# A change to a kernel

A Trainium2 kernel in Tile. Each change is traced through the code before it is run; then its result is given, and at the end why.

## The inputs

From the reference program:

~~~python
kernel_name = 'mk_adj_resnorm_d1_adj_512_9267eb'
def setup_inputs(seed: int = 0):
    np.random.seed(seed)
    _w = jnp.asarray
    def _rec_inputs():
        import jax
        import jax.numpy as jnp
        _gk = jax.random.key(seed)
        x = -0.0002928 + 1 * jax.random.normal(jax.random.fold_in(_gk, 1), (16, 1024, 512), jnp.float32)
        _w = (1.0 + jnp.arange(1024, dtype=jnp.float32)) ** -0.5
        _w = _w / _w.mean()
        _pij = jnp.clip(0.00390625 * _w[:, None] * _w[None, :], 0.0, 1.0)
        _a = jax.random.uniform(jax.random.fold_in(_gk, 2), (1024, 1024)) < _pij
        _af = _a.astype(jnp.float32)
        adj = _af
        return x, adj
    x, adj = _rec_inputs()
    def _L0_gnn_setup():
        import jax, jax.numpy as jnp
        import numpy as np
        B, N, D, H = (4, 2048, 512, 8)
        HD = D // H
        key = jax.random.key(seed)
        ks = jax.random.split(key, 10)
        x = jax.random.normal(ks[0], (B, N, D), dtype=jnp.float32)
        adj = (jax.random.uniform(ks[1], (N, N)) < 0.1).astype(jnp.float32)
        s = 1.0 / np.sqrt(D)
        Wq = jax.random.normal(ks[2], (D, D), dtype=jnp.float32) * s
        Wk = jax.random.normal(ks[3], (D, D), dtype=jnp.float32) * s
        Wv = jax.random.normal(ks[4], (D, D), dtype=jnp.float32) * s
        Wo = jax.random.normal(ks[5], (D, D), dtype=jnp.float32) * s
        bq = jnp.zeros((D,), jnp.float32)
        bk = jnp.zeros((D,), jnp.float32)
        bv = jnp.zeros((D,), jnp.float32)
        bo = jnp.zeros((D,), jnp.float32)
        return {'x': x, 'adj': adj, 'Wq': Wq, 'bq': bq, 'Wk': Wk, 'bk': bk, 'Wv': Wv, 'bv': bv, 'Wo': Wo, 'bo': bo}
    _L0_gnn_all = _L0_gnn_setup()
    _L0_gnn_in = {k: v for k, v in _L0_gnn_all.items() if k in ('Wq', 'bq', 'Wk', 'bk', 'Wv', 'bv', 'Wo', 'bo', )}
    del _L0_gnn_all
    return {
        "x": x,
        "adj": adj,
        "L0_gnn_Wq": _L0_gnn_in["Wq"],
        "L0_gnn_bq": _L0_gnn_in["bq"],
        "L0_gnn_Wk": _L0_gnn_in["Wk"],
        "L0_gnn_bk": _L0_gnn_in["bk"],
        "L0_gnn_Wv": _L0_gnn_in["Wv"],
        "L0_gnn_bv": _L0_gnn_in["bv"],
        "L0_gnn_Wo": _L0_gnn_in["Wo"],
        "L0_gnn_bo": _L0_gnn_in["bo"],
    }
~~~

## The kernel

This version passes the check below.

~~~python
from contextlib import ExitStack
import concourse.bass as bass
import concourse.tile as tile
from concourse import mybir
from concourse.bass import ds, ts
from concourse.masks import make_identity
from concourse._compat import with_exitstack
F32 = mybir.dt.float32
BF16 = mybir.dt.bfloat16
I32 = mybir.dt.int32
AF = mybir.ActivationFunctionType
OP = mybir.AluOpType
AX = mybir.AxisListType
HEADS = 8
EPS = 1e-5
NEG = 1e9
LIMIT = 28.0
OWN = (7, 3, 3, 1, 1, 2, 2, 2)
BLOCKS = (5, 2, 1, 2, 2, 1, 1, 1)
DEGREE = (80, 16, 16, 16, 16, 16, 16, 16)
AHEAD = 8
KG_BUFS, QG_BUFS, QT_BUFS, PV_BUFS = 8, 4, 3, 5
NO_ROW = 65536.0
LAZY = 2
ROWS = 3
EARLY = 10
LEAD_IN = 34
EDGES_FROM = (-33, -20, -16, -12, -8, -4, 1, 6)
PRODUCT = 0.86
SUM = 0.87
TRANSPOSE = 0.44
LEAD_SHARE = 3.45
P = 128
def tile_general(tc, ident, W, wk, wv, bias_qk, bo_bc, x, adj, out):
    nc = tc.nc
    B, N, D = x.shape
    HD = D // HEADS
    NPAIR = D // P
    NT = N // P
    HALF = N // 2
    scale = 1.0 / HD ** 0.5
    with tc.tile_pool(name="gwork", bufs=1) as work, tc.tile_pool(name="gsmall", bufs=2) as small, \
            tc.tile_pool(name="gpsum", bufs=1, space=bass.MemoryType.PSUM) as psum:
        W = dict(W)
        for name, w in (("k", wk), ("v", wv)):
            W[name] = work.tile([P, NPAIR, D], F32, name=f"g_w{name}")
            nc.sync.dma_start(W[name], w.rearrange("(c p) e -> p c e", p=P))
        neg_half = work.tile([P, 1], F32, name="g_neg_half")
        nc.gpsimd.memset(neg_half, -0.5)
        with tc.For_i(0, B, 1) as b:
            xs = work.tile([P, NT, D], F32, name="g_x")
            nc.sync.dma_start(xs, x[ds(b, 1), :, :].rearrange("o (t p) d -> p (o t) d", p=P))
            xT = work.tile([P, NPAIR, N], F32, name="g_xT")
            for c in range(NPAIR):
                p = psum.tile([P, 2, HALF], F32, tag="g_big", name=f"g_pxT_{c}", bufs=3)
                for t in range(NT):
                    nc.tensor.transpose(p[:, t // 4, ts(t % 4, P)], xs[:, t, ts(c, P)], ident)
                nc.vector.tensor_copy(xT[:, c, :], p.rearrange("p a n -> p (a n)"))
            v = work.tile([P, NT, D], F32, name="g_v")
            for t in range(NT):
                p = psum.tile([P, 2, HALF], F32, tag="g_big", name=f"g_pv_{t}", bufs=3)
                for c in range(NPAIR):
                    nc.tensor.matmul(p[:, 0, :], xT[:, c, ts(t, P)], W["v"][:, c, :], start=(c == 0), stop=(c == NPAIR - 1))
                nc.scalar.copy(v[:, t, :], p[:, 0, :])
            oT = work.tile([P, NPAIR, N], F32, name="g_oT")
            for hp in range(NPAIR):
                qk = []
                for i, name in enumerate("qk"):
                    p = psum.tile([P, 2, HALF], F32, tag="g_big", name=f"g_p{name}_{hp}", bufs=3)
                    for c in range(NPAIR):
                        for n in range(2):
                            nc.tensor.matmul(
                                p[:, n, :], W[name][:, c, ts(hp, P)], xT[:, c, ts(n, HALF)],
                                start=(c == 0), stop=(c == NPAIR - 1),
                            )
                    s = work.tile([P, N], F32, tag=f"g_{name}T", name=f"g_{name}T_{hp}")
                    k = i * NPAIR + hp
                    nc.vector.tensor_scalar(
                        s, p.rearrange("p a n -> p (a n)"), bias_qk[:, k:k + 1], scale if i == 0 else 1.0,
                        op0=OP.add, op1=OP.mult,
                    )
                    qk.append(s)
                q, k = qk
                for qt in range(NT):
                    m = work.tile([P, N], F32, tag="g_m", name=f"g_m_{hp}_{qt}", bufs=2)
                    nc.sync.dma_start(m, adj[ds(qt * P, P), :])
                    nc.gpsimd.tensor_scalar(m, m, -1.0, NEG, op0=OP.add, op1=OP.mult)
                    av = psum.tile([P, P], F32, tag="g_av", name=f"g_av_{hp}_{qt}")
                    for h in range(2):
                        sc = psum.tile([P, 2, HALF], F32, tag="g_big", name=f"g_sc_{hp}_{qt}_{h}", bufs=3)
                        for n in range(2):
                            nc.tensor.matmul(
                                sc[:, n, :], q[ts(h, HD), ts(qt, P)], k[ts(h, HD), ts(n, HALF)], start=True, stop=True
                            )
                        e = work.tile([P, N], F32, tag="g_e", name=f"g_e_{hp}_{qt}_{h}", bufs=2)
                        st = small.tile([P, 3], F32, name="g_st")
                        nc.vector.tensor_tensor_reduce(
                            out=e, in0=sc.rearrange("p a n -> p (a n)"), in1=m,
                            scale=-1.0, scalar=3.0e38, op0=OP.add, op1=OP.min, accum_out=st[:, 0:1],
                        )
                        nc.scalar.activation(e, e, AF.Exp, bias=st[:, 0:1], scale=-1.0, accum_out=st[:, 1:2])
                        nc.vector.reciprocal(st[:, 2:3], st[:, 1:2])
                        nc.vector.tensor_scalar(e, e, st[:, 2:3], None, op0=OP.mult)
                        pt = psum.tile([P, 2, HALF], F32, tag="g_big", name=f"g_pt_{hp}_{qt}_{h}", bufs=3)
                        for t in range(NT):
                            nc.tensor.transpose(pt[:, t // 4, ts(t % 4, P)], e[:, ts(t, P)], ident)
                        eT = work.tile([P, NT, P], F32, tag="g_eT", name=f"g_eT_{hp}_{qt}_{h}", bufs=2)
                        nc.scalar.copy(eT.rearrange("p t q -> p (t q)"), pt.rearrange("p a n -> p (a n)"))
                        for t in range(NT):
                            nc.tensor.matmul(
                                av[ts(h, HD), :], v[:, t, ds(hp * P + h * HD, HD)], eT[:, t, :],
                                start=(t == 0), stop=(t == NT - 1),
                            )
                    nc.vector.tensor_copy(oT[:, hp, ts(qt, P)], av)
            for t in range(NT):
                p = psum.tile([P, 2, HALF], F32, tag="g_big", name=f"g_po_{t}", bufs=3)
                for c in range(NPAIR):
                    nc.tensor.matmul(p[:, 0, :], oT[:, c, ts(t, P)], W["o"][:, c, :], start=(c == 0), stop=(c == NPAIR - 1))
                y = xs[:, t, :]
                nc.vector.tensor_tensor(y, p[:, 0, :], y, op=OP.add)
                nc.vector.tensor_tensor(y, y, bo_bc, op=OP.add)
                stats = small.tile([P, nc.vector.BN_STATS_DIM], F32, name="g_stats")
                mv = small.tile([P, nc.vector.BN_AGGR_DIM], F32, name="g_mv")
                nc.vector.bn_stats(stats, y)
                nc.vector.bn_aggr(mv, stats)
                rstd = small.tile([P, 1], F32, name="g_rstd")
                nc.vector.tensor_scalar(rstd, mv[:, 1:2], EPS, None, op0=OP.add)
                nc.gpsimd.tensor_tensor(rstd, rstd, neg_half, op=OP.pow)
                nc.vector.tensor_scalar(y, y, mv[:, 0:1], rstd, op0=OP.subtract, op1=OP.mult)
            nc.sync.dma_start(out[ds(b, 1), :, :].rearrange("o (t p) d -> p (o t) d", p=P), xs)
@with_exitstack
def kernel_body(
    ctx: ExitStack,
    tc: tile.TileContext,
    x: bass.AP,
    adj: bass.AP,
    wq: bass.AP,
    bq: bass.AP,
    wk: bass.AP,
    bk: bass.AP,
    wv: bass.AP,
    bv: bass.AP,
    wo: bass.AP,
    bo: bass.AP,
    out: bass.AP,
):
    nc = tc.nc
    B, N, D = x.shape
    HD = D // HEADS
    NPAIR = D // P
    NT = N // P
    HALF = N // 2
    HD2 = D // 2
    scale = 1.0 / HD ** 0.5
    assert N == 1024 and D == 512 and HD == 64 and max(BLOCKS) <= NT
    NS = sum(BLOCKS)
    NB = NS + sum(OWN)
    first = [sum(BLOCKS[:t]) for t in range(NT)]
    own = [sum(OWN[:t]) for t in range(NT)]
    const = ctx.enter_context(tc.tile_pool(name="const", bufs=1))
    ident = const.tile([P, P], F32, name="ident")
    make_identity(nc, ident)
    W = {}
    for name in "qo":
        W[name] = const.tile([P, NPAIR, D], F32, name=f"w{name}")
    bias_qk = const.tile([P, 2 * NPAIR], F32, name="bias_qk")
    bo_bc = const.tile([P, D], F32, name="bo_bc")
    flag = const.tile([1, 1], I32, name="flag")
    def broadcast(t, v):
        nc.scalar.dma_start(t, bass.AP(tensor=v.tensor, offset=v.offset, ap=[[0, P], [1, D]]))
    def load_w(t, w):
        nc.scalar.dma_start(t, w.rearrange("(c p) e -> p c e", p=P))
    with ExitStack() as main:
        one = main.enter_context(tc.tile_pool(name="one", bufs=1))
        work = main.enter_context(tc.tile_pool(name="work", bufs=1))
        small = main.enter_context(tc.tile_pool(name="small", bufs=4))
        psum = main.enter_context(tc.tile_pool(name="psum", bufs=1, space=bass.MemoryType.PSUM))
        dram = main.enter_context(tc.tile_pool(name="dram", bufs=1, space=bass.MemoryType.DRAM))
        def fill_psum(name):
            return psum.tile([P, HALF], F32, tag="fill", name=name, bufs=4)
        neg_half = one.tile([P, 1], F32, name="neg_half")
        nc.gpsimd.memset(neg_half, -0.5)
        neg_one = one.tile([P, 1], F32, name="neg_one")
        nc.gpsimd.memset(neg_one, -1.0)
        mean = one.tile([P, 1], F32, name="mean")
        nc.gpsimd.memset(mean, 1.0 / N)
        place = one.tile([P, N], F32, name="place")
        nc.gpsimd.iota(place, pattern=[[1, N]], base=1, channel_multiplier=0, allow_small_or_imprecise_dtypes=True)
        placed = one.tile([P, max(BLOCKS)], F32, name="placed")
        nc.gpsimd.iota(placed, pattern=[[P, max(BLOCKS)]], base=1, channel_multiplier=1, allow_small_or_imprecise_dtypes=True)
        query = one.tile([P, NT], F32, name="query")
        nc.gpsimd.iota(query, pattern=[[P, NT]], base=0, channel_multiplier=1, allow_small_or_imprecise_dtypes=True)
        before = one.tile([P, P], F32, name="before")
        bq_bc = one.tile([P, D], F32, name="bq_bc")
        bk_norm = one.tile([P, 1], F32, name="bk_norm")
        B11, B21, B22, T1, T2, T3, T4 = (
            one.tile([P, 2, D], F32, name=name) for name in ("b11", "b21", "b22", "t1", "t2", "t3", "t4")
        )
        B12 = [None]
        sums = one.tile([P, NS, P], F32, name="sums")
        key_row = one.tile([P, NB], I32, name="key_row")
        query_row = one.tile([P, NS], I32, name="query_row")
        absent = one.tile([P, NB - NS], F32, name="absent")
        check = one.tile([P, 2 * NT], F32, name="check")
        gmax = one.tile([P, 2 * B], F32, name="gmax")
        kv_rows = [dram.tile([N + 1, 2 * D], F32, name=f"kv_rows_{i}") for i in range(ROWS)]
        q_rows = [dram.tile([N, D], F32, name=f"q_rows_{i}") for i in range(ROWS)]
        zero = work.tile([1, D], F32, tag="q", name="zero", bufs=2)
        nc.gpsimd.memset(zero, 0.0)
        bias_rows = one.tile([2 * NPAIR, P], F32, name="bias_rows")
        bv_rows = one.tile([NPAIR, P], F32, name="bv_rows")
        def loads():
            load_w(W["q"], wq)
            broadcast(bq_bc, bq)
            nc.vector.tensor_scalar(bq_bc, bq_bc, scale, None, op0=OP.mult)
            yield
            B12[0] = work.tile([P, 2, D], F32, tag="kv", name="b12", bufs=5)
            load_w(B11, wk[0:HD2, :])
            load_w(B21, wk[HD2:D, :])
            load_w(B12[0], wv[0:HD2, :])
            load_w(B22, wv[HD2:D, :])
            for _ in range(3):
                yield
            load_w(W["o"], wo)
            for i in range(ROWS):
                nc.scalar.dma_start(kv_rows[i][N:N + 1, 0:D], zero)
            nc.vector.tensor_scalar(before, place[:, 0:P], -1.0, query[:, 0:1], op0=OP.add, op1=OP.is_gt)
            yield
            nc.vector.tensor_tensor(T1, B12[0], B11, op=OP.subtract)
            yield
            nc.vector.tensor_tensor(T2, B22, T1, op=OP.subtract)
            yield
            nc.vector.tensor_tensor(T3, B22, B12[0], op=OP.subtract)
            nc.vector.tensor_tensor(T4, B21, T2, op=OP.subtract)
            yield
            broadcast(bo_bc, bo)
            nc.scalar.dma_start(bias_rows[0:NPAIR, :], bq.rearrange("(c p) -> c p", p=P))
            nc.scalar.dma_start(bias_rows[NPAIR:, :], bk.rearrange("(c p) -> c p", p=P))
            nc.scalar.dma_start(bv_rows, bv.rearrange("(c p) -> c p", p=P))
        def bias_setup():
            bk_bc = work.tile([P, D], F32, tag="y", name="bk_bc", bufs=4)
            broadcast(bk_bc, bk)
            yield
            n8 = small.tile([P, HEADS], F32, name="bk_norms")
            nc.vector.tensor_tensor(bk_bc, bk_bc, bk_bc, op=OP.mult)
            nc.vector.tensor_reduce(n8, bk_bc.rearrange("p (h d) -> p h d", d=HD), axis=AX.X, op=OP.add)
            nc.vector.tensor_reduce(bk_norm, n8, axis=AX.X, op=OP.max)
            yield
            pb = fill_psum("pb")
            nc.tensor.transpose(pb[:, 0:2 * NPAIR], bias_rows, ident[:2 * NPAIR, :2 * NPAIR])
            nc.tensor.transpose(pb[:, 2 * NPAIR:3 * NPAIR], bv_rows, ident[:NPAIR, :NPAIR])
            yield
            nc.vector.tensor_copy(bias_qk, pb[:, 0:2 * NPAIR])
            bv_col = one.tile([P, NPAIR], F32, name="bv_col")
            nc.vector.tensor_copy(bv_col, pb[:, 2 * NPAIR:3 * NPAIR])
            bvb = work.tile([P, NPAIR, P], F32, tag="y", name="bvb", bufs=4)
            nc.vector.tensor_copy(bvb, bv_col[:, :, None].to_broadcast([P, NPAIR, P]))
            yield
            pb = fill_psum("pb3")
            for c in range(NPAIR):
                nc.tensor.matmul(pb, bvb[:, c, :], W["o"][:, c, :], start=(c == 0), stop=(c == NPAIR - 1))
            yield
            nc.vector.tensor_tensor(bo_bc, pb, bo_bc, op=OP.add)
        now, plan, rest, urgent = [0], {}, {}, []
        def later(k, fn):
            plan.setdefault(now[0] + k, []).append(fn)
        def later_last(k, fn):
            rest.setdefault(now[0] + k, []).append(fn)
        def edges(t):
            nb, J, K = BLOCKS[t], DEGREE[t], OWN[t]
            a = work.tile([P, N], F32, tag="kv", name=f"a_{t}", bufs=5)
            nc.sync.dma_start(a, adj[ds(t * P, P), :])
            for _ in range(3):
                yield
            v = work.tile([P, N], F32, tag="kv", name=f"codes_{t}", bufs=5)
            nc.gpsimd.tensor_tensor(v, a, place[:, 0:N], op=OP.mult)
            st = small.tile([P, 4], F32, name="est")
            deg, end, lim, off = (st[:, i:i + 1] for i in range(4))
            kl = small.tile([P, J + 2], F32, tag=f"kl{J}", name=f"kl_{t}", bufs=2)
            kr = small.tile([P, max(OWN)], F32, tag="kr", name=f"kr_{t}", bufs=2)
            yield
            nc.scalar.activation(a, a, AF.Copy, accum_out=deg)
            nc.scalar.activation(a, a, AF.Square, bias=neg_one, scale=2.0)
            nc.scalar.activation(a, a, AF.Square, bias=neg_one, accum_out=check[:, t:t + 1])
            yield
            for r in range(J // 8):
                nc.vector.max(out=kl[:, ts(r, 8)], in_=v)
                if r < J // 8 - 1:
                    nc.vector.scalar_tensor_tensor(
                        v, v, kl[:, r * 8 + 7:r * 8 + 8], v, op0=OP.is_lt, op1=OP.mult
                    )
                    yield
            nc.vector.tensor_scalar(off, kl[:, 0:1], 0.0, N + 1.0, op0=OP.is_le, op1=OP.mult)
            nc.vector.tensor_tensor(kl[:, 0:1], kl[:, 0:1], off, op=OP.add)
            rows, missing = kr[:, 0:K], absent[:, own[t]:own[t] + K]
            nc.vector.tensor_scalar(rows, kl[:, 0:K], -1.0, float(N), op0=OP.add, op1=OP.min)
            nc.vector.tensor_scalar(missing, rows, 0.0, None, op0=OP.is_lt)
            yield
            nc.vector.scalar_tensor_tensor(
                key_row[:, NS + own[t]:NS + own[t] + K], missing, NO_ROW, rows, op0=OP.mult, op1=OP.max
            )
            nc.vector.tensor_scalar(missing, missing, -NEG, None, op0=OP.mult)
            nc.vector.tensor_scalar(deg, deg, -float(K), 0.0, op0=OP.add, op1=OP.max)
            yield
            po = fill_psum(f"poff_{t}")
            nc.tensor.matmul(po[:, 0:1], before, deg, start=True, stop=True)
            yield
            nc.vector.tensor_copy(off, po[:, 0:1])
            nc.vector.tensor_scalar(kl[:, J:J + 1], po[:, 0:1], -float(K), None, op0=OP.add)
            nc.vector.tensor_copy(kl[:, J + 1:J + 2], query[:, t:t + 1])
            nc.vector.tensor_tensor(end, off, deg, op=OP.add)
            nc.vector.tensor_scalar(lim, end, -float(nb * P), 0.0, op0=OP.add, op1=OP.max)
            nc.vector.scalar_tensor_tensor(
                check[:, NT + t:NT + t + 1], deg, float(K - J), lim, op0=OP.add, op1=OP.max
            )
            of = work.tile([P, max(BLOCKS) * P], F32, tag="of", name=f"of_{t}", bufs=1)
            o, span = of[:, 0:nb * P], place[:, 0:nb * P]
            nc.vector.tensor_scalar(o, span, off, None, op0=OP.is_gt)
            nc.vector.scalar_tensor_tensor(o, span, end, o, op0=OP.is_le, op1=OP.mult)
            yield
            step = min(nb, HALF // (J + 2))
            assert step * J <= D
            for i0 in range(0, nb, step):
                n = min(step, nb - i0)
                g0 = first[t] + i0
                pg = fill_psum(f"pe_{t}_{i0}")
                g = pg[:, 0:n * (J + 2)].rearrange("p (n j) -> p n j", n=n)
                for i in range(n):
                    nc.tensor.matmul(g[:, i, :], of[:, ts(i0 + i, P)], kl, start=True, stop=True)
                yield
                e = small.tile([P, 2, n], F32, tag=f"ee{n}", name=f"ee_{t}_{i0}", bufs=2)
                m = work.tile([P, D], F32, tag="qk", name=f"em_{t}_{i0}", bufs=2)[:, 0:n * J].rearrange("p (n j) -> p n j", n=n)
                nc.vector.tensor_tensor(e[:, 0, :], placed[:, i0:i0 + n], g[:, :, J], op=OP.subtract)
                nc.vector.tensor_tensor(
                    m, place[:, None, 0:J].to_broadcast([P, n, J]), e[:, 0, :, None].to_broadcast([P, n, J]),
                    op=OP.is_equal,
                )
                nc.vector.tensor_tensor(m, g[:, :, 0:J], m, op=OP.mult)
                nc.vector.tensor_reduce(e[:, 1, :], m, axis=AX.X, op=OP.add)
                nc.vector.tensor_scalar(e[:, 1, :], e[:, 1, :], -1.0, None, op0=OP.add)
                nc.vector.tensor_scalar(e[:, 0, :], e[:, 1, :], 0.0, NO_ROW, op0=OP.is_lt, op1=OP.mult)
                nc.vector.tensor_tensor(key_row[:, g0:g0 + n], e[:, 1, :], e[:, 0, :], op=OP.max)
                nc.vector.tensor_copy(query_row[:, g0:g0 + n], g[:, :, J + 1])
            for i0 in range(0, nb, 4):
                n = min(4, nb - i0)
                pt = fill_psum(f"pof_{t}_{i0}")
                for i in range(n):
                    nc.tensor.transpose(pt[:, ts(i, P)], of[:, ts(i0 + i, P)], ident)
                yield
                nc.scalar.copy(
                    sums[:, first[t] + i0:first[t] + i0 + n, :], pt[:, 0:n * P].rearrange("p (n q) -> p n q", n=n)
                )
        X, XT, SX, KV, VSUM, NRM, Y, OT, PS = {}, {}, {}, {}, {}, {}, {}, {}, {}
        set_up = {}
        def load_x(b, t):
            if b < B:
                X[b, t] = work.tile([P, D], F32, tag="x", name=f"x_{b}_{t}", bufs=3)
                nc.sync.dma_start(X[b, t], x[b, ds(t * P, P), :])
        def transpose_x(b, t):
            def pe():
                xs = X.pop((b, t))
                p = fill_psum(f"pxT_{b}_{t}")
                for c in range(NPAIR):
                    nc.tensor.transpose(p[:, ts(c, P)], xs[:, ts(c, P)], ident)
                def out():
                    XT[b, t] = work.tile([P, D], F32, tag="xT", name=f"xT_{b}_{t}", bufs=4)
                    nc.scalar.copy(XT[b, t], p)
                    n = b * NT + t + 3
                    load_x(n // NT, n % NT)
                    if t % 2 and (b, t) != (0, 1):
                        later(1, combine)
                def combine():
                    s = [work.tile([P, HD2], F32, tag=f"s{i}", name=f"s{i}_{b}_{t}", bufs=1 + i // 4) for i in (1, 2, 3, 4)]
                    x0, x1 = XT[b, t - 1], XT[b, t]
                    nc.vector.tensor_tensor(s[0], x1[:, 0:HD2], x1[:, HD2:D], op=OP.add)
                    nc.vector.tensor_tensor(s[2], x0[:, 0:HD2], x1[:, 0:HD2], op=OP.subtract)
                    nc.vector.tensor_tensor(s[1], s[0], x0[:, 0:HD2], op=OP.subtract)
                    nc.vector.tensor_tensor(s[3], x0[:, HD2:D], s[1], op=OP.subtract)
                    SX[b, t // 2] = s
                later(1, out)
            return [(TRANSPOSE, pe, None)]
        def product(name, lhs, w, out):
            def unit(c):
                if c == 0:
                    PS[name] = fill_psum(name)
                p = PS[name]
                nc.tensor.matmul(p, lhs()[:, ts(c, P)], w[:, c, :], start=(c == 0), stop=(c == NPAIR - 1))
                if c == NPAIR - 1:
                    del PS[name]
                    later(1, lambda: out(p))
            return [(PRODUCT, lambda c=c: unit(c), None) for c in range(NPAIR)]
        def norm(b, t, i, s):
            if t == 0 and i == 0:
                NRM[b] = work.tile([P, 2, NT, HEADS], F32, tag="nrm", name=f"nrm_{b}", bufs=2)
            for h in range(HEADS):
                sq = work.tile([P, HD], F32, tag="sq", name=f"sq_{b}_{t}_{i}_{h}", bufs=2)
                nc.scalar.activation(sq, s[:, ts(h, HD)], AF.Square, accum_out=NRM[b][:, i, t, h:h + 1])
        def pair(b, j):
            tt = 2 * j, 2 * j + 1
            R = {}
            def new_kv(i):
                KV[b, tt[i]] = work.tile([P, 2 * D], F32, tag="kv", name=f"kv_{b}_{tt[i]}", bufs=5)
                return KV[b, tt[i]]
            def out_q(i, p):
                assert gathered[0] >= NB * (b - ROWS + 1)
                q = work.tile([P, D], F32, tag="q", name=f"q_{b}_{tt[i]}", bufs=2)
                nc.vector.scalar_tensor_tensor(q, p, scale, bq_bc, op0=OP.mult, op1=OP.add)
                nc.sync.dma_start(q_rows[b % ROWS][ds(tt[i] * P, P), :], q)
                later_last(1, lambda: norm(b, tt[i], 0, q))
            def out_k(i, p):
                kv = new_kv(i)
                nc.scalar.copy(kv[:, 0:D], p)
                later_last(1, lambda: norm(b, tt[i], 1, kv[:, 0:D]))
            def out_v(i, p):
                nc.scalar.copy(KV[b, tt[i]][:, D:], p)
                send(i)
            def send(i):
                kv = KV[b, tt[i]]
                nc.sync.dma_start(kv_rows[b % ROWS][ds(tt[i] * P, P), :], kv)
                R["sent"] = R.get("sent", 0) + 1
                if R["sent"] == 2:
                    later(1, add_v)
                    if j == NT // 2 - 1:
                        later(2, lambda: urgent.append(mean_pe))
            def add_v():
                kv = [KV.pop((b, t))[:, D:] for t in tt]
                if j == 0:
                    VSUM[b] = work.tile([P, D], F32, tag="vsum", name=f"vsum_{b}", bufs=1)
                    nc.vector.tensor_tensor(VSUM[b], kv[0], kv[1], op=OP.add)
                else:
                    for v in kv:
                        nc.vector.tensor_tensor(VSUM[b], VSUM[b], v, op=OP.add)
            def mean_pe():
                p = fill_psum(f"pm_{b}")
                nc.tensor.matmul(p[0:1, :], mean, VSUM.pop(b), start=True, stop=True)
                def out():
                    m = work.tile([1, D], F32, tag="q", name=f"mean_{b}", bufs=2)
                    nc.scalar.copy(m, p[0:1, :])
                    nc.sync.dma_start(kv_rows[b % ROWS][N:N + 1, D:], m)
                    set_up[b] = True
                    nrm = NRM.pop(b)
                    for i in range(2):
                        nc.vector.tensor_reduce(
                            gmax[:, i * B + b:i * B + b + 1], nrm[:, i, :, :], axis=AX.XY, op=OP.max
                        )
                later(1, out)
            def lhs(i):
                return lambda: XT[b, tt[i]]
            q0, q1 = (product(f"pq_{b}_{tt[i]}", lhs(i), W["q"], lambda p, i=i: out_q(i, p)) for i in range(2))
            n = b * NT + 2 * j + 2
            xt = [u for t in (n, n + 1) if t < B * NT for u in transpose_x(t // NT, t % NT)]
            if (b, j) == (0, 0):
                def plain(i, name, top, bottom, out):
                    def unit(c):
                        if c == 0:
                            PS[name] = fill_psum(name)
                        w = top() if c < 2 else bottom
                        nc.tensor.matmul(PS[name], XT[b, tt[i]][:, ts(c, P)], w[:, c % 2, :], start=(c == 0), stop=(c == 3))
                        if c == 3:
                            p = PS.pop(name)
                            later(1, lambda: out(i, p))
                    return [(PRODUCT, lambda c=c: unit(c), None) for c in range(NPAIR)]
                units = q0 + q1 + xt
                for i in range(2):
                    units += plain(i, f"pk_{i}", lambda: B11, B21, out_k)
                for i in range(2):
                    units += plain(i, f"pv_{i}", lambda: B12[0], B22, out_v)
                return units
            def a(i, h):
                return XT[b, tt[i]][:, ts(h, HD2)]
            def unit(bank, left, right, first, after, need):
                def pe():
                    if first:
                        R[bank] = fill_psum(f"p{bank}_{b}_{j}") if bank[0] == "p" else psum.tile(
                            [P, HALF], F32, tag=bank, name=f"{bank}_{b}_{j}", bufs=1
                        )
                    l = left()
                    for c in range(2):
                        nc.tensor.matmul(
                            R[bank], l[:, ts(c, P)], right[:, c, :], start=(first and c == 0), stop=(c == 1),
                            skip_group_check=True,
                        )
                    later(1, after)
                return [(2 * PRODUCT, pe, lambda: (need is None or need in R) and (b, j) in SX)]
            def temp(name):
                R[name] = work.tile([P, D], F32, tag=name, name=f"{name}_{b}_{j}", bufs=1)
                return R[name]
            def out_e():
                nc.scalar.copy(temp("e"), R["x"])
            def out_w():
                nc.vector.tensor_tensor(temp("w"), R["p6"], R["e"], op=OP.add)
            def out_g():
                nc.vector.tensor_tensor(temp("g"), R["p7"], R["w"], op=OP.add)
            def out_k1():
                kv = KV[b, tt[1]]
                nc.vector.tensor_tensor(kv[:, 0:D], R["p4"], R["g"], op=OP.add)
                send(1)
                later_last(1, lambda: norm(b, tt[1], 1, kv[:, 0:D]))
            def out_v1():
                nc.vector.tensor_tensor(new_kv(1)[:, D:], R["z"], R["g"], op=OP.add)
                R["v1"] = True
            def out_v0():
                nc.vector.tensor_tensor(KV[b, tt[0]][:, D:], R["z"], R["w"], op=OP.add)
                send(0)
            def s(i):
                return lambda: SX[b, j][i - 1]
            units = []
            units += unit("x", lambda: a(0, 0), B11, True, out_e, None)
            units += unit("p6", s(2), T2, True, out_w, None)
            units += q0
            units += unit("x", lambda: a(0, 1), B21, False, lambda: out_k(0, R["x"]), "e")
            units += unit("p7", s(3), T3, True, out_g, None)
            units += xt
            units += unit("z", s(1), T1, True, out_v1, None)
            units += q1
            units += unit("p4", lambda: a(1, 1), T4, True, out_k1, None)
            units += unit("z", s(4), B22, False, out_v0, "v1")
            return units
        loaded = {}
        def load_y(b, t):
            Y[b, t] = work.tile([P, D], F32, tag="y", name=f"y_{b}_{t}", bufs=4)
            loaded[b, t] = now[0]
            nc.sync.dma_start(Y[b, t], x[b, ds(t * P, P), :])
            later(2, lambda: nc.gpsimd.tensor_tensor(Y[b, t], Y[b, t], bo_bc, op=OP.add))
        def finish(b, t):
            def out(p):
                OT.pop((b, t))
                y = Y[b, t]
                st = small.tile([P, 5], F32, name="stats", bufs=6)
                nc.vector.scalar_tensor_tensor(y, p, 1.0, y, op0=OP.mult, op1=OP.add, accum_out=st[:, 0:1])
                def centre():
                    nc.vector.tensor_scalar(st[:, 1:2], st[:, 0:1], -1.0 / D, None, op0=OP.mult)
                def spread():
                    sq = work.tile([P, D], F32, tag="ysq", name=f"ysq_{b}_{t}", bufs=1)
                    nc.scalar.activation(sq, y, AF.Square, bias=st[:, 1:2], accum_out=st[:, 2:3])
                def root():
                    nc.gpsimd.tensor_scalar(st[:, 2:3], st[:, 2:3], 1.0 / D, EPS, op0=OP.mult, op1=OP.add)
                    nc.gpsimd.tensor_tensor(st[:, 3:4], st[:, 2:3], neg_half, op=OP.pow)
                    nc.gpsimd.tensor_tensor(st[:, 4:5], st[:, 3:4], st[:, 1:2], op=OP.mult)
                def norm_out():
                    nc.scalar.activation(y, y, AF.Identity, bias=st[:, 4:5], scale=st[:, 3:4])
                    nc.sync.dma_start(out_ap[b, ds(t * P, P), :], y)
                    del Y[b, t]
                later(1, centre)
                later_last(1, spread)
                later(2, root)
                later_last(4, norm_out)
            out_ap = out_dram
            return product(f"po_{b}_{t}", lambda: OT[b, t], W["o"], out)
        KG, QG, PV, PSUM, QT = {}, {}, {}, {}, {}
        blocks = [(b, t, i) for b in range(B) for t in range(NT) for i in range(OWN[t] + BLOCKS[t])]
        def gather(n):
            b, t, i = blocks[n]
            if i == 0:
                QT[b, t] = work.tile([P, D], F32, tag="qt", name=f"qt_{b}_{t}", bufs=QT_BUFS)
                nc.sync.dma_start(QT[b, t], q_rows[b % ROWS][ds(t * P, P), :])
            if i < OWN[t]:
                g = NS + own[t] + i
            else:
                g = first[t] + i - OWN[t]
                QG[n] = work.tile([P, D], F32, tag="qg", name=f"qg_{n}", bufs=QG_BUFS)
                nc.gpsimd.indirect_dma_start(
                    out=QG[n], out_offset=None, in_=q_rows[b % ROWS],
                    in_offset=bass.IndirectOffsetOnAxis(ap=query_row[:, g:g + 1], axis=0),
                )
            KG[n] = work.tile([P, 2 * D], F32, tag="kvg", name=f"kvg_{n}", bufs=KG_BUFS)
            nc.gpsimd.indirect_dma_start(
                out=KG[n], out_offset=None, in_=kv_rows[b % ROWS],
                in_offset=bass.IndirectOffsetOnAxis(ap=key_row[:, g:g + 1], axis=0),
                bounds_check=N, oob_is_err=False,
            )
        S = {}
        QK = {}
        def products(n):
            b, t, i = blocks[n]
            if i < OWN[t]:
                q = QT[b, t] if i < OWN[t] - 1 else QT.pop((b, t))
            else:
                q = QG.pop(n)
            QK[n] = work.tile([P, D], F32, tag="qk", name=f"qk_{n}", bufs=2)
            nc.vector.tensor_tensor(QK[n], q, KG[n][:, 0:D], op=OP.mult)
        def scores(n):
            S[n] = small.tile([P, HEADS], F32, tag="s", name=f"s_{n}", bufs=4)
            nc.vector.tensor_reduce(S[n], QK.pop(n).rearrange("p (h d) -> p h d", d=HD), axis=AX.X, op=OP.add)
        def exponentials(n):
            b, t, i = blocks[n]
            if i == 0:
                PV[n] = work.tile([P, D + HEADS], F32, tag="pv0", name=f"pv_{n}", bufs=2)
            else:
                PV[n] = work.tile([P, D + HEADS], F32, tag="pv", name=f"pv_{n}", bufs=PV_BUFS)
            bias = absent[:, own[t] + i:own[t] + i + 1] if i < OWN[t] else 0.0
            nc.scalar.activation(PV[n][:, D:], S.pop(n), AF.Exp, bias=bias)
        def by_act(n):
            b, t, i = blocks[n]
            return 0 < i < OWN[t] or ((b == B - 1 or i >= OWN[t]) and n % 2 == 0)
        def weigh(n):
            v, pv = KG.pop(n), PV[n]
            if by_act(n):
                for h in range(HEADS):
                    nc.scalar.activation(
                        pv[:, ts(h, HD)], v[:, ds(D + h * HD, HD)], AF.Copy, scale=pv[:, D + h:D + h + 1]
                    )
                return
            nc.vector.tensor_tensor(
                pv[:, 0:D].rearrange("p (h d) -> p h d", d=HD),
                v[:, D:].rearrange("p (h d) -> p h d", d=HD),
                pv[:, D:, None].to_broadcast([P, HEADS, HD]), op=OP.mult,
            )
        def add_own(n):
            b, t, i = blocks[n]
            pv = PV.pop(n)
            if i == 0:
                PV[b, t] = pv
            else:
                nc.vector.tensor_tensor(PV[b, t], PV[b, t], pv, op=OP.add)
        def add_up(n):
            b, t, i = blocks[n]
            i -= OWN[t]
            if i == 0:
                PSUM[b, t] = psum.tile([P, 2, HALF], F32, tag="sum", name=f"sum_{b}_{t}", bufs=1)
            m, pv = sums[:, first[t] + i, :], PV.pop(n)
            kw = dict(start=(i == 0), stop=(i == BLOCKS[t] - 1))
            nc.tensor.matmul(PSUM[b, t][:, 0, 0:HD2], m, pv[:, 0:HD2], **kw)
            nc.tensor.matmul(PSUM[b, t][:, 1, 0:HD2 + HEADS], m, pv[:, HD2:], **kw)
        def normalise(b, t):
            s, pv = PSUM.pop((b, t)), PV.pop((b, t))
            o = work.tile([P, D], F32, tag="o", name=f"o_{b}_{t}", bufs=2)
            r = small.tile([P, HEADS], F32, tag="rden", name=f"rden_{b}_{t}", bufs=2)
            nc.vector.tensor_tensor(r, s[:, 1, HD2:HD2 + HEADS], pv[:, D:], op=OP.add)
            nc.vector.tensor_tensor(
                o.rearrange("p (a d) -> p a d", a=2), s[:, :, 0:HD2], pv[:, 0:D].rearrange("p (a d) -> p a d", a=2),
                op=OP.add,
            )
            nc.vector.reciprocal(r, r)
            o8 = o.rearrange("p (h d) -> p h d", d=HD)
            nc.vector.tensor_tensor(o8, o8, r[:, :, None].to_broadcast([P, HEADS, HD]), op=OP.mult)
            def transpose():
                p = fill_psum(f"poT_{b}_{t}")
                for c in range(NPAIR):
                    nc.tensor.transpose(p[:, ts(c, P)], o[:, ts(c, P)], ident)
                def out():
                    OT[b, t] = work.tile([P, D], F32, tag="oT", name=f"oT_{b}_{t}", bufs=LAZY + 2)
                    nc.scalar.copy(OT[b, t], p)
                    later(1, lambda: done.append((b, t)))
                later(1, out)
            later(1, lambda: urgent.append(transpose))
        def guard():
            g = small.tile([P, 4], F32, name="g")
            for i in range(2):
                nc.vector.tensor_reduce(g[:, i:i + 1], gmax[:, ts(i, B)], axis=AX.X, op=OP.max)
            nc.vector.tensor_reduce(g[:, 2:3], check, axis=AX.X, op=OP.max)
            nc.vector.tensor_copy(g[:, 3:4], bk_norm)
            yield
            pg = fill_psum("pgt")
            nc.tensor.transpose(pg[0:4, 0:P], g, ident)
            yield
            m = small.tile([4, 1], F32, name="gm")
            nc.vector.tensor_reduce(m, pg[0:4, 0:P], axis=AX.X, op=OP.max)
            yield
            pg = fill_psum("pgt2")
            nc.tensor.transpose(pg[0:1, 0:4], m, ident[0:4, 0:4])
            yield
            r = small.tile([1, 8], F32, name="r")
            nc.vector.tensor_copy(r[:, 0:4], pg[0:1, 0:4])
            yield
            half = neg_half[0:1, 0:1]
            for i in (0, 1, 3):
                nc.gpsimd.tensor_scalar(r[:, i:i + 1], r[:, i:i + 1], 1e-30, None, op0=OP.max)
                nc.gpsimd.tensor_tensor(r[:, 4 + i:5 + i], r[:, i:i + 1], half, op=OP.pow)
                nc.gpsimd.tensor_tensor(r[:, i:i + 1], r[:, i:i + 1], r[:, 4 + i:5 + i], op=OP.mult)
            yield
            nc.vector.tensor_tensor(r[:, 4:5], r[:, 1:2], r[:, 3:4], op=OP.add)
            nc.vector.tensor_tensor(r[:, 4:5], r[:, 4:5], r[:, 0:1], op=OP.mult)
            nc.vector.tensor_scalar(r[:, 4:5], r[:, 4:5], LIMIT, None, op0=OP.is_le)
            nc.vector.tensor_scalar(r[:, 5:6], r[:, 2:3], 0.0, None, op0=OP.is_le)
            nc.vector.tensor_tensor(r[:, 6:7], r[:, 4:5], r[:, 5:6], op=OP.mult)
            nc.vector.tensor_scalar(flag, r[:, 6:7], -1.0, 1.0, op0=OP.mult, op1=OP.add)
        out_dram = out
        done, gathered = [], [0]
        for i in range(KG_BUFS):
            nc.gpsimd.memset(work.tile([P, 2 * D], F32, tag="kvg", name=f"kvg_first_{i}", bufs=KG_BUFS), 0.0)
        total = len(blocks)
        prep = {}
        for t in range(NT):
            prep.setdefault(EDGES_FROM[t], []).append(edges(t))
        prep.setdefault(12 - LEAD_IN, []).append(bias_setup())
        preps = [loads()]
        prep.setdefault((B - 1) * NB, []).append(guard())
        with tc.manual_schedule():
            fronts = transpose_x(0, 0) + transpose_x(0, 1)
            for b in range(B):
                for j in range(NT // 2):
                    fronts += pair(b, j)
            fronts_time = sum(u[0] for u in fronts)
            batch_time = fronts_time / B
            finishing, last_finish = [], -LEAD_IN
            credit = 0.0
            for t in range(3):
                load_x(0, t)
            n = -LEAD_IN
            while n < total or plan or rest or urgent or done or finishing:
                now[0] = n
                if n < 0:
                    share = LEAD_SHARE if n > -LEAD_IN else TRANSPOSE * 1.5
                elif n % NB == 0:
                    left = sum(u[0] for u in fronts)
                    goal = fronts_time - (n // NB + 2 + EARLY / NB) * batch_time
                    share = (max(0.0, left - goal) + NT * NPAIR * PRODUCT + NS * SUM) / NB
                if 0 <= n + 3 < total:
                    exponentials(n + 3)
                if 0 <= n + 4 < total:
                    products(n + 4)
                while gathered[0] < min(n + AHEAD + 1, total) and blocks[gathered[0]][0] in set_up:
                    gather(gathered[0])
                    gathered[0] += 1
                if 0 <= n + 1 < total and not by_act(n + 1):
                    weigh(n + 1)
                if 0 <= n < total and blocks[n][2] < OWN[blocks[n][1]]:
                    add_own(n)
                if 0 <= n + 4 < total:
                    scores(n + 4)
                if 1 <= n <= total and (n == total or blocks[n][2] == 0):
                    normalise(*blocks[n - 1][:2])
                for fn in plan.pop(n, ()):
                    fn()
                if 0 <= n + 2 < total and by_act(n + 2):
                    weigh(n + 2)
                for fn in rest.pop(n, ()):
                    fn()
                credit += share
                if 0 <= n < total and blocks[n][2] >= OWN[blocks[n][1]]:
                    add_up(n)
                    credit -= SUM
                for tile_done in done[:2 if not fronts else 1 if len(done) >= LAZY else 0]:
                    if tile_done not in Y:
                        load_y(*tile_done)
                first_unit = True
                while credit > 0 or urgent:
                    if urgent and not (first_unit and fronts):
                        urgent.pop(0)()
                        continue
                    if not finishing and len(done) > (LAZY if fronts else 0) and n > loaded.get(done[0], n) and n > last_finish + 1:
                        finishing = finish(*done.pop(0))
                        last_finish = n
                    units = finishing or fronts
                    if not units:
                        if urgent:
                            urgent.pop(0)()
                            continue
                        break
                    cost, fn, ready = units[0]
                    if ready and not ready():
                        if urgent:
                            urgent.pop(0)()
                            continue
                        break
                    del units[0]
                    fn()
                    credit -= cost
                    first_unit = False
                credit = min(credit, share)
                preps += prep.pop(n, [])
                preps = [g for g in preps if next(g, True) is None]
                n += 1
    word = nc.values_load(
        flag[0:1, 0:1], min_val=0, max_val=1, skip_runtime_bounds_check_because="the guard writes 0 or 1"
    )
    with tc.If(word > 0):
        tile_general(tc, ident, W, wk, wv, bias_qk, bo_bc, x, adj, out)
_INS = ['x', 'adj', 'L0_gnn_Wq', 'L0_gnn_bq', 'L0_gnn_Wk', 'L0_gnn_bk', 'L0_gnn_Wv', 'L0_gnn_bv', 'L0_gnn_Wo', 'L0_gnn_bo']
_OUTS = [((16, 1024, 512), 'float32')]
def kernel(**inputs):
    import numpy as _np
    import concourse.bacc as _bacc
    import concourse.tile as _tile
    from concourse import mybir as _mybir
    from concourse.bass_utils import run_bass_kernel_spmd as _run
    nc = _bacc.Bacc("TRN2", target_bir_lowering=False, num_devices=1)
    arrays, args = {}, []
    for name in _INS:
        a = _np.ascontiguousarray(inputs[name])
        arrays[f"in_{name}_dram"] = a
        args.append(nc.dram_tensor(f"in_{name}_dram", a.shape, _mybir.dt.from_np(a.dtype), kind="ExternalInput").ap())
    for i, (shape, dtype) in enumerate(_OUTS):
        dt = _mybir.dt.from_np(_np.dtype(dtype))
        args.append(nc.dram_tensor(f"out_{i}_dram", shape, dt, kind="ExternalOutput").ap())
    with _tile.TileContext(nc) as tc:
        kernel_body(tc, *args)
    r = _run(nc, [arrays], core_ids=[0])
    got = tuple(r.results[0][f"out_{i}_dram"] for i in range(len(_OUTS)))
    return got[0]
~~~

## The check

Each version is built for the chip and then run in the instruction-level simulator with its race detector on. The run must end, and the outputs must be finite and agree with the reference within bounds. A version can fail by a data race, a semaphore race, a deadlock, NaN or inf, wrong values, a read of memory that it has not written, or a refusal by the build. The simulator fills memory that was never written with NaN and refuses most reads of bytes that still belong to an earlier tile. Tile gives a tile its slot at its first write; tiles of one tag take their slots in the order in which the code first writes them, while other ready work may be reordered; a deadlock over slots is found when the kernel is built.

## Change 1, to the kernel above

~~~diff
--- before.py
+++ after.py
@@ -25,7 +25,7 @@
 ROWS = 3
 EARLY = 10
 LEAD_IN = 34
-EDGES_FROM = (-33, -20, -16, -12, -8, -4, 1, 6)
+EDGES_FROM = (-33, -26, -22, -17, -12, -7, -2, 4)
 PRODUCT = 0.86
 SUM = 0.87
 TRANSPOSE = 0.44
@@ -592,7 +592,7 @@
             nc.scalar.activation(PV[n][:, D:], S.pop(n), AF.Exp, bias=bias)
         def by_act(n):
             b, t, i = blocks[n]
-            return 0 < i < OWN[t] or ((b == B - 1 or i >= OWN[t]) and n % 2 == 0)
+            return 0 < i < OWN[t] or ((b in (0, B - 1) or i >= OWN[t]) and n % 2 == 0)
         def weigh(n):
             v, pv = KG.pop(n), PV[n]
             if by_act(n):
@@ -644,6 +644,8 @@
                     later(1, lambda: done.append((b, t)))
                 later(1, out)
             later(1, lambda: urgent.append(transpose))
+            if not fronts:
+                coming.append((b, t))
         def guard():
             g = small.tile([P, 4], F32, name="g")
             for i in range(2):
@@ -676,7 +678,7 @@
             nc.vector.tensor_tensor(r[:, 6:7], r[:, 4:5], r[:, 5:6], op=OP.mult)
             nc.vector.tensor_scalar(flag, r[:, 6:7], -1.0, 1.0, op0=OP.mult, op1=OP.add)
         out_dram = out
-        done, gathered = [], [0]
+        done, coming, gathered, fronts = [], [], [0], []
         for i in range(KG_BUFS):
             nc.gpsimd.memset(work.tile([P, 2 * D], F32, tag="kvg", name=f"kvg_first_{i}", bufs=KG_BUFS), 0.0)
         total = len(blocks)
@@ -687,7 +689,7 @@
         preps = [loads()]
         prep.setdefault((B - 1) * NB, []).append(guard())
         with tc.manual_schedule():
-            fronts = transpose_x(0, 0) + transpose_x(0, 1)
+            fronts += transpose_x(0, 0) + transpose_x(0, 1)
             for b in range(B):
                 for j in range(NT // 2):
                     fronts += pair(b, j)
@@ -731,9 +733,10 @@
                 if 0 <= n < total and blocks[n][2] >= OWN[blocks[n][1]]:
                     add_up(n)
                     credit -= SUM
-                for tile_done in done[:2 if not fronts else 1 if len(done) >= LAZY else 0]:
-                    if tile_done not in Y:
+                for tile_done in done[:0 if fronts and len(done) < LAZY else 1 if fronts else 2] + coming:
+                    if tile_done not in loaded:
                         load_y(*tile_done)
+                coming.clear()
                 first_unit = True
                 while credit > 0 or urgent:
                     if urgent and not (first_unit and fronts):
~~~

### Trace

1. The hunks in order.
- `EDGES_FROM`: `edges(t)` starts earlier for t = 1..7; touches tags `kv` (5 bufs), `fill` (4), `of` (1), `qk` (2), `kl16`, and `key_row`, `query_row`, `absent`, `sums`.
- `by_act`: batch 0 blocks with i == 0 and even n are weighed on ScalarE; tags `pv0`, `kvg`.
- `normalise`: appends to `coming` when `fronts` is empty.
- `coming` and `fronts` are created beside `done`; `fronts +=`.
- Load loop: adds `coming`, tests `loaded` instead of `Y`; tag `y`, `bufs=4`.

2. Constants: NS = 15, sum(OWN) = 21, NB = 36, total = 576. Tiles start at n = 0, 12, 17, 21, 24, 27, 30, 33 within a batch.

3. `fronts +=` extends the list that `normalise` closes over, and `del units[0]` shrinks that same list. The names exist before the first `normalise` call at n = 12.

4. Slice: `done[:0 if fronts and len(done) < LAZY else 1 if fronts else 2]` gives 0, 1 or 2 in the same cases as before. `load_y` sets `Y` and `loaded` together. A tile in `done` is not yet deleted from `Y`, because `del Y[b, t]` follows `done.pop(0)`. The `loaded` test therefore selects the same tiles and loads none twice.

5. `by_act`: blocks with i == 0 at even n are 0, 12, 24, 30. `exponentials(k)` writes `PV[k][:, D:]` at step k-3. The ScalarE weigh at step k-2 reads it as `scale`, and `add_own(k)` comes at step k. `KG[k]` was gathered before `products(k)` at k-4. The `pv0` tile is first written in `exponentials`, which does not move. The same branch already serves batch 15 with SBUF fp32 operands, which ScalarE may read and write.

6. When does `edges(0)` release `of`? The first `next` runs at -33, so segment k runs at -33+k. There are 5 yields before the max loop, 9 in it (J = 80) and 3 more, so `of` is written in segment 17, at -16. With step = min(5, 512//82 = 6) = 5, the matmuls and the first transposes run at -15 and -14, and the last transpose of `of` at -13.

7. `edges(1)` has J = 16: `v` is last read in segment 6, `po` comes in segment 8, `of` in segment 9. Starting at -26, `of_1` is written at -17, before `of_0` at -16. Its readers are the matmuls in segment 10 (-16) and the transposes in segment 11 (-15).

8. Can `of_0` get the single slot? At -16 the list order is `edges(0)` and then `edges(1)`. The `of_0` write on VectorE, `tensor_scalar(o, span, off, ...)`, needs `of_1` released. The last reader of `of_1` is `transpose(pt..., of...)` for `pof_1_0`, issued on TensorE at -15.

9. Order on TensorE at -15: `preps` keeps `edges(0)` ahead of `edges(1)`, since `preps += prep.pop(n, [])` appends in start order. `edges(0)` issues `matmul(g[:, i, :], of[...], kl)` on `of_0` first. `edges(1)` then runs segment 11: its VectorE work on `pe_1_0`, followed by the transposes of `of_1`. The Trainium skill's page "PSUM — Partial Sum Buffer" states that matmuls start and complete in program order and that the VectorE queue is strict FIFO. In code order the `of_0` matmul waits for the `of_0` write, that write waits for the `of_1` transposes, and those sit behind the matmul. That is a cycle.

10. The segment counts decide the finding, so they are counted again for `edges(0)`. Segment 0 issues the DMA. The three yields end segments 0, 1, 2. Segment 3 is the GpSimd product. The yield after `kr` ends 3, and the activations are segment 4. So four yields plus one, and the max loop starts in segment 5. Rounds r = 0..8 end segments 5..13. Segment 14 holds r = 9 up to `missing`. Segment 15 holds `key_row`, segment 16 `po`, segment 17 `of`. The step is -33+17 = -16, as found.

11. The same count for `edges(1)`: r = 0 in segment 5, r = 1 in 6, `key_row` in 7, `po` in 8, `of` in 9, matmuls in 10, transposes in 11. Start: `prep.pop(-26)` is appended and `next` runs in the same step, so segment 0 is -26, segment 9 is -17 and segment 11 is -15. The lifetimes in code order are `of_1` from -17 to -15 and `of_0` from -16 to -13, and they overlap in one slot. In the passing code `of_1` was written at -11, after -13.

12. Can reordering break the cycle? The dataflow alone is acyclic: the `of_1` transposes need only `of_1`, `ident` and a `fill` slot. But all of this stands inside `with tc.manual_schedule():`, whose name says that code order is kept; its body is not printed. Suppose that ready work could pass anyway. The `fill` tag is first written in code order, and at -15 `pe_0_0` is written before `pof_1_0`. `pe_0_0` is written by the matmul that reads `of_0`. So `pof_1_0` cannot be written before `of_0` exists, and `of_0` cannot exist before the `pof_1_0` transposes release `of_1`. The cycle holds through the tag order as well.

13. Python assertions before scheduling: `gathered[0] >= NB * (b - ROWS + 1)` depends on `credit` and `set_up`, which this change leaves alone. `step * J` is 400 for t = 0 and at most 32 otherwise, both within 512. Tracing reaches the scheduler.

14. The remaining starts, briefly. `edges(2)` at -22 writes `of` at -13, after the `edges(0)` transpose of that step in list order, and reads it until -11. `edges(3)` writes at -8, `edges(4)` at -3, then 2, 7, 13, each lifetime three steps, with no overlap. All indices are written earlier than before, so no gather reads them sooner than their write.

15. The `kv` tag is tighter: `a_0`, `b12`, `codes_0` (live to -19), `a_1` at -26, `codes_1` at -23, `a_2` at -22. `a_0` is released after -29; `b12` is held until the `pv_i` products and the `T3` subtraction in `loads()`. This may add pressure at 5 slots, but it is not certain. For `y`, at the tail `coming` loads at `normalise`, and a tile lives about ten steps against a new one every three, close to 4 slots. Both would also end as slot deadlocks.

16. Weighing: the overlap of `of_1` and `of_0` in a one-slot tag, with the `fill` order closing the cycle, holds on every schedule and is met at the build. The `kv` and `y` pressure is only possible and has the same kind of outcome. The forecast is a deadlock found when the kernel is built.

Verdict before the run: it deadlocks (chance of passing: 6 in 100).

### Result

The version deadlocked.

~~~text
DeadlockException: Deadlock detected!
Tile of_0_678 (needed by I-679, InstTensorScalarPtr from kernel.py::318) is waiting for a slot of tag 'of' of pool 'work' (bufs=1); all of that tag's slots are held by of_1_646.
If the tiles on a line above must be live at the same time, raise bufs= for their tag or give some of them another tag.
  line 790, in kernel: with _tile.TileContext(nc) as tc:
~~~

## Trying a fix

Steps 8 and 9 found it: of_0_678, needed by I-679, waits for the bufs=1 slot held by of_1_646. The -26 start sets it off, so starts must follow of_0's last read. Step 15's y suspicion recounts to five tiles near n = 528; loads need a cap.

~~~diff
--- before.py
+++ after.py
@@ -26,5 +26,5 @@
 EARLY = 10
 LEAD_IN = 34
-EDGES_FROM = (-33, -26, -22, -17, -12, -7, -2, 4)
+EDGES_FROM = (-33, -21, -18, -15, -12, -7, -2, 4)
 PRODUCT = 0.86
 SUM = 0.87
@@ -735,5 +735,5 @@
                     credit -= SUM
                 for tile_done in done[:0 if fronts and len(done) < LAZY else 1 if fronts else 2] + coming:
-                    if tile_done not in loaded:
+                    if tile_done not in loaded and len(Y) < 4:
                         load_y(*tile_done)
                 coming.clear()
~~~

Now `of_1` is written at -12, after `of_0`'s last read at -13, and later `of` tiles at -9, -6 and -3 each follow the last reader. At most three `a`/`codes` tiles meet two KV tiles, filling `kv` exactly; `kl16` stays at two. The cap leaves a refused tile to `done[:2]`, so none is lost. Closer starts put two edge tiles in `fill` at once, but VectorE or ScalarE frees them without later matmuls. A pass is likely. Chance of passing: 83 in 100.

The patched version passed the check.

The run confirms that the patched version builds and passes; it was not run on a chip. The starts cure the `of` fault; tiles 1 to 3 give up part of their earlier start. The cap was not run alone, so the five `y` tiles stay unproven. "starts must follow of_0's last read" is false: -21 precedes -13; the write of `of_1` follows it. If SBUF has the space, `bufs=2` for `of` would give `of_0` and `of_1` separate slots; that was not run.

## Why change 1 failed

The rule comes from the code and the message: the `of` allocation has `bufs=1`, so one tile's last reader must be able to run before the next tile's first write. Before the change, the start -20 protected these lines: it put the write of `of_1` after the last transpose of `of_0`. The message does not name the rest of the cycle; steps 9 and 12 take it from the code.

On a chip. The build stops while the instructions are being ordered, so no program exists and nothing reaches a chip.

The trace in hindsight. Steps 8 and 9 decided it. The counts in steps 10 and 11 hold on recount.

Step 14 is false in "All indices are written earlier than before": `edges(0)` still starts at -33, so tile 0's indices do not move. Step 13 is too wide in saying that the change leaves `credit` alone: a load from `coming` can let `finish` start sooner at the tail, and its units spend `credit`. `fronts` is empty by then, so the step's conclusion about the assertion stands.

Step 12 read `manual_schedule` from its name, since the body is not printed, but its `fill` argument did not need it. Step 15's "about ten steps" was an estimate.

The message names only `of`. The patched version builds, so it has no slot deadlock on `kv` or `y`. It moved the starts and capped the loads together, so whether the failing version would meet one there once `of` is cleared is not run.

To carry over. When the start steps of interleaved generators are moved, count yields to each tile's first write and last read for every tag they share, and compare the tiles held at once with its `bufs`. Where they exceed it, the last read that frees a slot must not wait for the tile that needs that slot. A short generator started later can take the slot just before a long one needs it.
